# A change to a kernel

A Trainium2 kernel in raw Bass. Each change is traced through the code before it is run; then its result is given, and at the end why.

## The inputs

From the reference program:

~~~python
kernel_name = 'mk_adj_resnorm_d4_adj_r2_419e8f'
~~~

The reference program's inputs, by name, type and shape:

~~~text
x: float32 [64, 128, 256]
adj: float32 [64, 128, 128]
nodemask: bool [64, 128]
L0_gnn_W_qkv: float32 [256, 1536]
L0_gnn_W_out: float32 [512, 256]
L0_gnn_b_out: float32 [256]
L1_gnn_W1: float32 [512, 256]
L1_gnn_b1: float32 [512]
L1_gnn_gamma: float32 [512]
L1_gnn_beta: float32 [512]
L1_gnn_W2: float32 [256, 512]
L1_gnn_b2: float32 [256]
L2_gnn_Wv: float32 [256, 256]
L2_gnn_bv: float32 [256]
L2_gnn_aw: float32 [512, 1]
L2_gnn_ab: float32 [1]
L2_gnn_Wk: float32 [3, 256, 256]
L2_gnn_bk: float32 [3, 256]
L3_gnn_W: float32 [256, 512]
~~~

## The kernel

This version passes the check below. Parts that the changes do not touch are left out, as marked.

~~~python
from contextlib import ExitStack
import concourse.bass as bass
from concourse import mybir
F32 = mybir.dt.float32
F32R = mybir.dt.float32r
BF16 = mybir.dt.bfloat16
U8 = mybir.dt.uint8
ALU = mybir.AluOpType
ACT = mybir.ActivationFunctionType
AX_X = mybir.AxisListType.X
AX_XY = mybir.AxisListType.XY
P = 128
HEADS = 8
DH = 64
# ... lines 15 to 21 left out
def gnn_stack_kernel(nc, x, adj, nodemask, W_qkv, W_out, b_out, W1, b1, gamma, beta, W2, b2,
                     Wv, bv, aw, ab, Wk, bk, W3, out):
    NG, N, D = x.shape
    G = 2
    ITERS = NG // G
    DC = D // P
    INNER = HEADS * DH
    IC = INNER // P
    DHID = W1.shape[0]
    HC = DHID // P
    QKB = 2 * INNER // P
# ... lines 33 to 35 left out
    with ctx:
# ... lines 37 to 40 left out
        def at(name, shape, dt=F32, keep=True):
            size = 1
            for n in shape[1:]:
                size *= n
            size *= {F32: 4, F32R: 4, BF16: 2, U8: 1}[dt]
            t = nc.alloc_sbuf_tensor_at(name, shape, dt, offset=place[0])
            place[0] += (size + 31) // 32 * 32
            assert place[0] <= arena_base + free - 32, (name, place[0])
            return t
        def pair(name, shape):
            return at(name + "_hi", shape, F32R), at(name + "_lo", shape, F32R)
        ident = at("ident", [P, P])
# ... lines 53 to 56 left out
        w2t = pair("w2t", [P, HC, D])
# ... lines 58 to 61 left out
        b1_bc = at("b1_bc", [P, DHID])
# ... lines 63 to 70 left out
        vh = at("vh", [P, G, HEADS, DH])
        z2 = pair("z2", [P, G, D + 2])
        wone = at("wone", [P, G, 2])
# ... lines 74 to 76 left out
        adj_in = at("adj_in", [P, G, P])
        mask_bc8 = at("mask_bc8", [P, G * P], U8)
        work_base = place[0]
        adjTb = at("adjTb", [P, G, P])
        gate = at("gate", [P, G, P])
# ... lines 82 to 94 stand in the diff
        x1 = at("x1", [P, G, D])
        x2 = at("x2", [P, G, D])
        x3 = at("x3", [P, G, D])
        xout = at("xout", [P, G, D])
        resid = at("resid", [P, G, D])
        x1_twice = at("x1_twice", [P, G, D])
# ... lines 101 to 106 stand in the diff
        al = at("al", [P, G, P])
        alT = pair("alT", [P, G, P])
        yv = at("yv", [P, G, D])
        yT = pair("yT", [P, G, D])
        za = at("za", [P, G, D])
        zb = pair("zb", [P, G, D])
        mcol = at("mcol", [P, G])
        cnt = at("cnt", [P, G])
        Be = at("Be", [P, G])
# ... lines 116 to 122 stand in the diff
        rA = at("rA", [P, G])
        neg_max = at("neg_max", [P, G, HEADS])
        row_sum = at("row_sum", [P, G, HEADS])
        rl = at("rl", [P, G, HEADS])
# ... lines 127 to 129 left out
        NORM0, NORMH, NORM1, NORM2, NORM3 = range(5)
        st = at("st", [P, 5, G, 6])
        mv = at("mv", [P, 5, G, 2])
        rs = at("rs", [P, 5, G, 2])
        early_base = place[0]
        adjT = at("adjT", [P, G, P])
        xT0 = pair("xT0", [P, DC, G, P])
        qk = at("qk", [P, QKB, G, P])
# ... lines 138 to 145 left out
        aw_bc = at("aw_bc", [P, 2, D])
        bv_bc = at("bv_bc", [P, D])
        ab_bc = at("ab_bc", [P, 1])
        bk_raw = at("bk_raw", [P, 3, D])
# ... lines 150 to 155 stand in the diff
        bprod = at("bprod", [P, 2, D])
        bsum = at("bsum", [P, 1])
        mask8 = at("mask8", [NG, P], U8)
        maskf = at("maskf", [NG, P])
        assert place[0] <= early_base
        PS = ctx.enter_context(nc.psum_tensor("PS", [P, 8, 512], F32))
        bA, bB, bD, bC, bE, bP, bQ, bR = range(8)
        def sem(name):
            return ctx.enter_context(nc.semaphore(name))
        ld_wqkv, ld_wout, ld_w1, ld_w2, ld_w3, ld_wk, ld_wv, ld_gate, ld_vec, ld_mask, ld_gb = (
            sem(n) for n in ("ld_wqkv", "ld_wout", "ld_w1", "ld_w2", "ld_w3", "ld_wk", "ld_wv", "ld_gate",
                             "ld_vec", "ld_mask", "ld_gb"))
        ident_ok = sem("ident_ok")
# ... lines 169 to 174 stand in the diff
        set_copy = sem("set_copy")
        set_hi = sem("set_hi")
        set_lo = sem("set_lo")
# ... lines 178 to 211 stand in the diff
            def count(self, ins):
                self.n += 1
                ins.then_inc(self.counter, 1)
                return self.n
            def wait(self, n):
                self.eng.wait_ge(self.counter, self.i * self.per_group + n)
            def done(self, ins):
                self.wait(self.count(ins))
        raw = wqkv_raw
        splits = []
        for c in range(DC):
            splits.append((raw[:, c, :, 0:2, :].rearrange("p h t d -> p t h d"), wqk[0][:, c], wqk[1][:, c], None,
                           (ld_wqkv, 16)))
# ... lines 225 to 231 stand in the diff
        for c in range(DC):
            splits.append((PS[:, 4 + c, :].rearrange("p (t o) -> p t o", t=2), w3t[0][:, c], w3t[1][:, c], None,
                           (set_pe, SET_W3)))
        FIRST_FROM_SBUF = len(splits)
        for k in range(2):
            splits.append((wk_raw[:, k], wk01[0][:, :, k, :], wk01[1][:, :, k, :], None, (ld_wk, 48)))
        splits.append((wk_raw[:, 2], wk2[0][:, :, 0:D], wk2[1][:, :, 0:D], None, (ld_wk, 48)))
# ... lines 239 to 245 stand in the diff
        N_SMALL = 3
        xg = x.rearrange("g n d -> n g d")
        ag = adj.rearrange("g n m -> n g m")
        og = out.rearrange("g n d -> n g d")
        mask_rows = nodemask.rearrange("(i g) n -> i (g n)", g=G)
        def set_up_done(eng):
# ... lines 252 to 254 left out
            eng.wait_ge(set_copy, N_COPIES)
# ... lines 256 to 258 left out
        dve_past, pool_past = sem("dve_past"), sem("pool_past")
# ... lines 260 to 263 left out
        def _(sp):
            sp.dma_start(wqkv_raw[:].rearrange("p c h t d -> p c (h t d)"),
                         W_qkv.rearrange("(c p) n -> p c n", p=P)).then_inc(ld_wqkv, 16)
            sp.dma_start(w2_raw[:], W2.rearrange("(c p) n -> p c n", p=P)).then_inc(ld_w2, 16)
            sp.dma_start(w1_raw[:], W1.rearrange("(c p) n -> p c n", p=P)).then_inc(ld_w1, 16)
            sp.dma_start(w3_raw[:], W3.rearrange("(c p) n -> p c n", p=P)).then_inc(ld_w3, 16)
            def load_group(i):
                sp.dma_start(adj_in[:], ag[:, bass.ds(i * G, G), :]).then_inc(a_in, 16)
                sp.dma_start(xin[:], xg[:, bass.ds(i * G, G), :]).then_inc(x_in, 16)
# ... lines 273 to 275 left out
            sp.dma_start(aw_bc[:], aw.rearrange("(t n) a -> t (n a)", t=2).partition_broadcast(P)).then_inc(ld_gate, 16)
            sp.dma_start(bv_bc[:], bv.partition_broadcast(P)).then_inc(ld_gate, 16)
            sp.dma_start(ab_bc[:], ab.partition_broadcast(P)).then_inc(ld_gate, 16)
            sp.dma_start(bk_raw[:], bk.partition_broadcast(P)).then_inc(ld_gate, 16)
            sp.dma_start(wout_raw[:], W_out.rearrange("(c p) n -> p c n", p=P)).then_inc(ld_wout, 16)
            for k in range(3):
                sp.dma_start(wk_raw[:, k], Wk[k].rearrange("(c p) n -> p c n", p=P)).then_inc(ld_wk, 16)
            def used(i):
# ... lines 284 to 290 stand in the diff
                sp.wait_ge(act_gate, i + 1)
                sp.wait_ge(pool_gate, i + 1)
            def store_group(j):
                sp.wait_ge(pool_out, j * G + G)
                sp.dma_start(og[:, bass.ds(j * G, G), :], xout[:]).then_inc(y_out, 16)
# ... lines 296 to 303 left out
            sp.wait_ge(y_out, 16 * ITERS)
        @block.tensor
        def _(pe):
# ... lines 307 to 313 left out
            def set_up():
# ... lines 315 to 320 left out
                last.then_inc(set_pe, 1)
# ... lines 322 to 325 left out
                last.then_inc(set_pe, 1)
                pe.wait_ge(ld_w3, 16)
                for c in range(DC):
                    for t in range(2):
                        for o in range(DC):
                            last = pe.transpose(PS[:, 4 + c, t * D + o * P:t * D + (o + 1) * P],
                                                w3_raw[:, o, t * D + c * P:t * D + (c + 1) * P], ident[:])
                last.then_inc(set_pe, 1)
                pe.wait_ge(set_copy, 1)
# ... lines 335 to 341 stand in the diff
                last.then_inc(set_pe, 1)
                pe.wait_ge(set_maskf, 1)
                pe.transpose(PS[:, bB, 0:NG], maskf[:], ident[0:NG, 0:NG]).then_inc(set_pe, 1)
            def adjT_(i, j):
# ... lines 346 to 350 left out
                last.then_inc(pe_adjT, 1)
            def xT0_(i):
                pe.wait_ge(x_in, i * 16 + 16)
                pe.wait_ge(act_OT, i * G)
                pe.wait_ge(dve_OT, i * G)
# ... lines 356 to 360 left out
            def qk_(i, k):
# ... lines 362 to 377 left out
                last.then_inc(pe_qk, 1)
            def D_(i):
                pe.wait_ge(act_adjT, i + 1)
                pe.wait_ge(dve_ax, i * G)
                pe.wait_ge(dve_HT, i + 1)
                pe.wait_ge(dve_wone, i + 1)
                for g in range(G):
                    last = pe.matmul(PS[:, bA, 2 * g:2 * g + 2], HT[:, g, :], wone[:, g, :], start=True, stop=True)
                last.then_inc(pe_D, 1)
            def v_(i, g):
                for c in range(DC):
# ... lines 389 to 404 stand in the diff
                    pe.wait_ge(act_mrow, i * 2 + 2)
                    pe.wait_ge(act_qk, i * 4 + 4)
                pe.wait_ge(act_v, i * G + t + 1)
                banks = ((bB, bD), (bC, bE))[t]
                for par in range(2):
                    p = par * DH
                    pe.matmul(PS[:, banks[par], :], mrow_l[p:p + DH, t, :],
                              mrow_r[p:p + DH, t:t + 1, :].to_broadcast([DH, HEADS // 2, P]),
                              start=True, stop=False, skip_group_check=True)
                for k in range(HEADS // 2):
                    for par in range(2):
                        p = par * DH
                        last = pe.matmul(PS[:, banks[par], k * P:(k + 1) * P], qk[p:p + DH, k, t, :],
                                         qk[p:p + DH, QKB // 2 + k, t, :], start=False,
# ... lines 419 to 425 stand in the diff
                    last = pe.transpose(PS[:, (bB, bD)[h // 4], (h % 4) * P:(h % 4 + 1) * P], prob[:, t, h, :],
                                        ident[:])
                last.then_inc(pe_PT, 1)
            def PV_(i, t):
                if t == 0:
                    pe.wait_ge(act_exp, i * 2 * G + 2 * G)
                    pe.wait_ge(act_v, i * G + G)
                pe.wait_ge(act_PT, i * G + t + 1)
# ... lines 434 to 440 stand in the diff
                pe.wait_ge(act_OT, i * G + t + 1)
                pe.wait_ge(dve_OT, i * G + t + 1)
                if t == 0:
                    pe.wait_ge(act_PT, i * G + G)
                for k in range(IC):
                    last = mm3(PS[:, (bB, bD)[t], 0:D], both(oT, A, t, k), both(wout, A, k),
                               start=(k == 0), stop=(k == IC - 1))
                last.then_inc(pe_y0, 1)
            def ax_(j, g, n):
                if g == 1 and n is not None:
                    pe.wait_ge(act_adjT, n + 1)
# ... lines 452 to 458 stand in the diff
                pe.wait_ge(act_ax, j * G + g + 1)
                pe.wait_ge(dve_ax, j * G + g + 1)
                for c in range(DC):
                    last = mm3(PS[:, (bR, bP)[g], :], both(axT, A, g, c), both(w1t, A, c),
# ... lines 463 to 482 stand in the diff
                    for g in range(G):
                        last = pe.transpose(PS[:, bR, (c * G + g) * P:(c * G + g + 1) * P],
                                            x2[:, g, c * P:(c + 1) * P], ident[:])
                last.then_inc(pe_xT2, 1)
            def xT3_(j, g):
                pe.wait_ge(dve_x3, j * G + g + 1)
                for c in range(DC):
                    last = pe.transpose(PS[:, (bQ, bR)[g], c * P:(c + 1) * P], x3[:, g, c * P:(c + 1) * P], ident[:])
                last.then_inc(pe_xT3, 1)
            def Z_(j, g, i):
                if g == 0:
                    pe.wait_ge(act_xT2, j + 1)
                    pe.wait_ge(dve_xT2, j + 1)
                elif i is not None:
                    pe.wait_ge(act_AT, i + 1)
# ... lines 498 to 530 left out
            def T3_(j, g):
                pe.wait_ge(pool_aT, j + 1)
                pe.wait_ge(act_za, j * G + g + 1)
                pe.wait_ge(act_zb, j * G + g + 1)
                pe.wait_ge(dve_zb, j * G + g + 1)
                mm3(PS[:, (bQ, bE)[g], 0:D], both(aT, A, g), both(zb, A, g)).then_inc(pe_T3, 1)
            def group(i, j, n):
# ... lines 538 to 544 left out
                if B:
                    h_(j, 1)
                if F:
                    D_(i)
# ... lines 549 to 567 stand in the diff
                    Z_(j, 0, i)
                if F:
                    PT_(i, 1)
                    PV_(i, 0)
                if B:
                    Z_(j, 1, i)
# ... lines 574 to 617 left out
        def _(act):
# ... lines 619 to 622 left out
            copy = ACT.Copy
            def set_up():
# ... lines 625 to 627 left out
                for n, (src, hi, lo, factor, (ready, value)) in enumerate(splits):
# ... lines 629 to 637 left out
                    if factor is None:
                        act.activation(hi, src, copy).then_inc(set_hi, 1)
                    else:
                        act.wait_ge(ld_gb, 32)
                        act.activation(hi, src, copy, scale=factor).then_inc(set_hi, 1)
                move(bw_bc[:], PS[:, bR, 0:D], SET_BW)
                move(mask_c[:], PS[:, bB, 0:NG], SET_MASK)
            def adjT_(i):
                act.wait_ge(pe_adjT, i + 1)
                act.wait_ge(act_adjTb, i)
                act.activation(adjT[:].rearrange("p g n -> p (g n)"), PS[:, bA, 0:G * P], copy).then_inc(act_adjT, 1)
            def xT0_(i):
                act.wait_ge(pe_xT0, i + 1)
# ... lines 651 to 657 stand in the diff
                act.wait_ge(pe_S, i * G)
                act.wait_ge(pool_gate, i)
                for dst, a in ((mrow_l, 0), (mrow_r, 2)):
                    act.activation(dst[:].rearrange("p g n -> p (g n)"), mask_bc8[:], ACT.Identity,
                                   bias=mask_ab[:, a + 1:a + 2], scale=mask_ab[:, a:a + 1]).then_inc(act_mrow, 1)
                act.wait_ge(dve_mcol, i + 1)
                for g in range(G):
                    act.activation(mbc[:, g * P:(g + 1) * P], mask_bc8[:, g * P:(g + 1) * P], copy,
                                   scale=mcol[:, g:g + 1]).then_inc(act_mbc, 1)
            def carry(i):
                act.wait_ge(dve_al, i * G)
                act.wait_ge(pool_aT, i)
                act.activation(adjTb[:], adjT[:], copy).then_inc(act_adjTb, 1)
            def qk_(i, k):
                act.wait_ge(pe_qk, i * 4 + k + 1)
                act.activation(qk[:, 2 * k:2 * k + 2].rearrange("p m g n -> p (m g n)"),
                               PS[:, (bC, bD)[k % 2], :], copy, scale=SCALE if k < 2 else 1.0).then_inc(act_qk, 1)
            def v_(i, g):
# ... lines 676 to 689 stand in the diff
                    last = act.activation(prob[:, t, h, :], PS[:, bank, k * P:(k + 1) * P], ACT.Exp,
                                          bias=neg_max[:, t, h:h + 1], accum_out=row_sum[:, t, h:h + 1])
                    if k == HEADS // 2 - 1:
# ... lines 693 to 700 stand in the diff
                act.activation(oT[0][:, t].rearrange("p k n -> p (k n)"), PS[:, (bC, bE)[t], :], copy).then_inc(act_OT, 1)
            def u_(j, g):
                act.wait_ge(dve_Dn, j + 1)
                act.activation(resid[:, g], bw_bc[:], copy, scale=rA[:, g:g + 1]).then_inc(act_u, 1)
            def x1_(j, g):
                act.wait_ge(dve_x1, j * G + g + 1)
                act.activation(x1_twice[:, g], x1[:, g], copy, scale=2.0).then_inc(act_x1, 1)
            def aT_(j):
                act.wait_ge(pe_T3, j * G)
                act.wait_ge(act_adjTb, j + 1)
                act.activation(aT[0][:], adjTb[:], copy).then_inc(act_aT, 1)
            def ax_(j, g):
                act.wait_ge(pe_ax, j * G + g + 1)
                act.activation(axT[0][:, g].rearrange("p c n -> p (c n)"), PS[:, (bP, bA)[g], 0:D], copy)\
                    .then_inc(act_ax, 1)
            def relu_(j, g):
                act.wait_ge(dve_hb, j * G + g + 1)
                act.activation(hid[:, g], hid[:, g], ACT.Relu).then_inc(act_relu, 1)
            def hT_(j, g):
# ... lines 720 to 725 stand in the diff
            def xT3_(j, g):
                act.wait_ge(pe_xT3, j * G + g + 1)
                act.activation(xT2[0][:, :, g, :], PS[:, (bQ, bR)[g], 0:D].rearrange("p (c n) -> p c n", c=DC), copy)\
                    .then_inc(act_xT3, 1)
            def Z01_(j, g):
                act.wait_ge(pe_Z01, j * G + g + 1)
                act.activation(z01[:, g].rearrange("p t d -> p (t d)"), PS[:, (bP, bR)[g], :], copy)\
                    .then_inc(act_Z01, 1)
            def Z2_(j, g):
                act.wait_ge(pe_Z2, j * G + g + 1)
                act.wait_ge(dve_sj, j * G + g + 1)
                act.activation(z2[0][:, g, 0:D], PS[:, (bQ, bA)[g], 0:D], copy).then_inc(act_Z2, 1)
            def E_(j, g):
                act.wait_ge(pe_si, j * G + g + 1)
# ... lines 740 to 743 left out
            def al_(j, g):
                act.wait_ge(dve_alw, j * G + g + 1)
                act.activation(alT[0][:, g], al[:, g], copy).then_inc(act_al, 1)
            def Y_(j, g):
# ... lines 748 to 753 left out
            def group(i, j, n):
# ... lines 755 to 769 left out
                if F:
                    v_(i, 0)
                    v_(i, 1)
                if B:
# ... lines 774 to 785 stand in the diff
                if F:
                    PT_(i, 0)
                if B:
                    Z01_(j, 0)
# ... lines 790 to 835 left out
        def _(dve):
            def f32(t):
                return t.bitcast(F32)
            def set_up():
                def rows():
                    dve.wait_ge(ld_mask, 16)
# ... lines 842 to 847 stand in the diff
                    dve.wait_ge(set_prod, 3)
                    dve.tensor_reduce(bsum[:], bprod[:], AX_XY, ALU.add).then_inc(set_small, 1)
                    dve.wait_ge(set_small, 1)
                    dve.tensor_tensor(gate_c[:, 0:1], bsum[:], ab_bc[:], ALU.add).then_inc(set_small, 1)
                    dve.tensor_reduce(bk_bc[:], bk_raw[:].rearrange("p k d -> p d k"), AX_X, ALU.add).then_inc(set_small, 1)
                for n, (src, hi, lo, factor, (ready, value)) in enumerate(splits):
                    if n == FIRST_FROM_PSUM:
# ... lines 855 to 860 stand in the diff
                    dve.wait_ge(set_hi, n + 1)
                    dve.wait_ge(ready, value)
                    if factor is None:
                        dve.tensor_tensor(lo, src, f32(hi), ALU.subtract).then_inc(set_lo, 1)
                    else:
                        dve.scalar_tensor_tensor(lo, src, factor, f32(hi), ALU.mult, ALU.subtract).then_inc(set_lo, 1)
            def low_part(lo, src, hi, hi_ready, value, done):
                dve.wait_ge(hi_ready, value)
                dve.tensor_tensor(lo, src, f32(hi), ALU.subtract).then_inc(done, 1)
            def stats(step, src, n, g, done):
                aggregate(step, step.count(dve.bn_stats(st[:, n, g], src)), n, g, done)
            def aggregate(step, counted, n, g, done):
                step.wait(counted)
                settle(dve)
                dve.bn_aggr(mv[:, n, g], st[:, n, g]).then_inc(done, 1)
            def normalise(dst, src, n, g, scale_ready, value, done):
                dve.wait_ge(scale_ready, value)
                dve.tensor_scalar(dst, src, mv[:, n, g, 0:1], rs[:, n, g, 1:2], ALU.subtract, ALU.mult)\
                    .then_inc(done, 1)
            def front(i):
                step = Steps(dve, dve_fstep, i, DVE_FSTEPS)
                counted = {}
                def xT0_():
                    low_part(xT0[1][:].rearrange("p c g n -> p (c g n)"), PS[:, bE, :],
                             xT0[0][:].rearrange("p c g n -> p (c g n)"), act_xT0, i + 1, dve_xT0)
                def incidence():
                    dve.wait_ge(act_adjT, i + 1)
                    dve.tensor_scalar(HT[:], adjT[:], 0.0, None, ALU.not_equal).then_inc(dve_HT, 1)
                    dve.tensor_copy(wone[:, :, 0:1], adjT[:, :, 0:1]).then_inc(dve_wone, 1)
                    dve.tensor_copy(mcol[:], mask_c[:, bass.ds(i * G, G)]).then_inc(dve_mcol, 1)
                def counts():
                    dve.wait_ge(dve_HT, i + 1)
                    step.done(dve.tensor_reduce(cnt[:], HT[:], AX_X, ALU.add))
                    step.done(dve.tensor_scalar(cnt[:], cnt[:], 1.0, None, ALU.max))
# ... lines 895 to 913 stand in the diff
                    dve.tensor_reduce(neg_max[:, t], scores, AX_X, ALU.max, negate=True).then_inc(dve_max, 1)
                def norm_(t, half):
# ... lines 916 to 928 stand in the diff
                def y0_(t):
                    dve.wait_ge(pe_y0, i * G + t + 1)
                    dve.wait_ge(pool_resid0, i + 1)
                    dve.tensor_tensor(ys0[:, t], PS[:, (bB, bD)[t], 0:D], ys0[:, t], ALU.add).then_inc(dve_y0, 1)
                def bn0_(t):
                    dve.wait_ge(dve_y0, i * G + t + 1)
                    counted[t] = step.count(dve.bn_stats(st[:, NORM0, t], ys0[:, t]))
                def mv0_(t):
# ... lines 937 to 943 stand in the diff
                def ax_(g):
                    low_part(axT[1][:, g].rearrange("p c n -> p (c n)"), PS[:, (bP, bA)[g], 0:D],
# ... lines 946 to 957 stand in the diff
                def y1_(g):
# ... lines 959 to 965 stand in the diff
                def xT2_():
                    low_part(xT2[1][:].rearrange("p c g n -> p (c g n)"), PS[:, bR, :],
                             xT2[0][:].rearrange("p c g n -> p (c g n)"), act_xT2, j + 1, dve_xT2)
                def xT3_(g):
                    low_part(xT2[1][:, :, g, :], PS[:, (bQ, bR)[g], 0:D].rearrange("p (c n) -> p c n", c=DC),
                             xT2[0][:, :, g, :], act_xT3, j * G + g + 1, dve_xT3)
                def Z_(g):
                    dve.wait_ge(pe_Z2, j * G + g + 1)
                    step.done(dve.tensor_tensor(sji[:, g, 0:2], PS[:, (bQ, bA)[g], D:D + 2], gate_c[:], ALU.add))
                    dve.tensor_scalar(sji[:, g, 2:3], sji[:, g, 0:1], SLOPE, None, ALU.mult).then_inc(dve_sj, 1)
                def z2_(g):
                    low_part(z2[1][:, g, 0:D], PS[:, (bQ, bA)[g], 0:D], z2[0][:, g, 0:D], act_Z2, j * G + g + 1,
                             dve_Z2)
                def gmax_(g):
                    dve.wait_ge(act_E, j * 2 * G + 2 * g + 2)
                    counted[g] = step.count(dve.tensor_tensor(al[:, g], e1[:, g], e2[:, g], ALU.max))
                def al_(g):
# ... lines 983 to 985 left out
                def all_(g):
# ... lines 987 to 989 left out
                def den_():
# ... lines 991 to 993 left out
                def Y_(g):
# ... lines 995 to 999 left out
                def Yl_():
                    low_part(yT[1][:, 0], yv[:, 0], yT[0][:, 0], act_Y, j * G + 1, dve_Yl)
                def o2_(g):
# ... lines 1003 to 1006 left out
                def y2_(g):
# ... lines 1008 to 1010 left out
                def bn2_(g):
                    step.wait(counted[g])
                    counted[g] = step.count(dve.bn_stats(st[:, NORM2, g], ysb[:, g]))
                def mv2_(g):
                    aggregate(step, counted[g], NORM2, g, dve_mv2)
                def x3_(g):
                    normalise(x3[:, g], ysb[:, g], NORM2, g, pool_rs2, j + 1, dve_x3)
                def deg_():
                    step.done(dve.tensor_scalar(degb[:], degf[:], DEG_EPS, None, ALU.max))
                    step.done(dve.reciprocal(degb[:], degb[:]))
                def zb_(g):
                    dve.wait_ge(act_za, j * G + g + 1)
                    low_part(zb[1][:, g], PS[:, (bP, bA)[g], D:2 * D], zb[0][:, g], act_zb, j * G + g + 1, dve_zb)
                def o3_(g):
                    dve.wait_ge(pe_T3, j * G + g + 1)
                    dve.scalar_tensor_tensor(ysb[:, g], PS[:, (bQ, bE)[g], 0:D], degb[:, g:g + 1], za[:, g],
                                             ALU.mult, ALU.add).then_inc(dve_o3, 1)
# ... lines 1028 to 1041 stand in the diff
                if F:
                    incidence()
                if B:
# ... lines 1045 to 1054 stand in the diff
                    deg_()
                if F:
                    counts()
                    max_(1)
                if B:
                    hT_(1)
                if F:
                    norm_(0, 0)
                if B:
                    y1_(0)
                if F:
                    norm_(0, 1)
                if B:
# ... lines 1068 to 1073 stand in the diff
                    xT2_()
                if F:
                    norm_(1, 1)
                if B:
                    Z_(0)
                    z2_(0)
# ... lines 1080 to 1148 left out
        def _(pool):
# ... lines 1150 to 1188 left out
            def scale(step, n, g, ready, value, graphs=1):
# ... lines 1190 to 1195 left out
            def front(i):
                step = Steps(pool, pool_fstep, i, POOL_FSTEPS)
                def operator():
                    pool.wait_ge(dve_Be, i + 1)
                    settle(pool)
                    for g in range(G):
                        pool.tensor_scalar(BHT[:, g], HT[:, g], Be[:, g:g + 1], None, ALU.mult)\
                            .then_inc(pool_BHT, 1)
                def resid_():
                    pool.wait_ge(x_in, i * 16 + 16)
                    pool.tensor_tensor(ys0[:], xin[:], bout_bc[:].unsqueeze(1).to_broadcast([P, G, D]), ALU.add)\
                        .then_inc(pool_resid0, 1)
                def gate_():
                    pool.wait_ge(act_gate, i + 1)
                    pool.wait_ge(act_mbc, i * G + G)
                    flat = gate[:].rearrange("p g n -> p (g n)")
                    step.done(pool.tensor_tensor(gate[:], gate[:], adj_in[:], ALU.add))
                    pool.tensor_tensor(flat, flat, mbc[:], ALU.mult).then_inc(pool_gate, 1)
                def rs0_(t):
                    scale(step, NORM0, t, dve_mv0, i * G + t + 1).then_inc(pool_rs0, 1)
                return step, operator, resid_, gate_, rs0_
            def back(j):
# ... lines 1218 to 1242 left out
                def Yl_():
# ... lines 1244 to 1247 left out
            def group(i, j, n):
                F, B = i is not None, j is not None
                if F:
                    fstep, operator, fresid_, gate_, rs0_ = front(i)
                if B:
                    bstep, resid_, rsh_, rs1_, rs2_, out_, aT_, z0_, Yl_ = back(j)
# ... lines 1254 to 1293 left out
def kernel(**inputs):
# ... lines 1295 to 1300 left out
    for name in _INS:
# ... lines 1302 to 1305 left out
        args.append(nc.dram_tensor(f"in_{name}_dram", a.shape, _mybir.dt.from_np(a.dtype), kind="ExternalInput").ap())
    shape = tuple(inputs["x"].shape)
    args.append(nc.dram_tensor("out_0_dram", shape, _mybir.dt.float32, kind="ExternalOutput").ap())
# ... lines 1309 to 1311 left out
~~~

## The check

Each version is built for the chip and then run in the instruction-level simulator with its race detector on. The run must end, and the outputs must be finite and agree with the reference within bounds. A version can fail by a data race, a semaphore race, a deadlock, NaN or inf, wrong values, a read of memory that it has not written, or a refusal by the build. The simulator fills memory that was never written with NaN and refuses most reads of bytes that still belong to an earlier tile.

## Change 1, to the kernel above

~~~diff
--- before.py
+++ after.py
@@ -82,13 +82,11 @@
         aT = pair("aT", [P, G, P])
         HT = at("HT", [P, G, P])
         BHT = at("BHT", [P, G, P])
-        DHn = at("DHn", [P, G, P])
-        DHT = at("DHT", [P, G, P])
-        AT = at("AT", [P, G, P])
+        hbh = at("hbh", [P, G, P])
         mbc = at("mbc", [P, G * P])
         xT2 = pair("xT2", [P, DC, G, P])
         prob = at("prob", [P, 2, HEADS, P])
-        probT = at("probT", [P, HEADS, P])
+        probT = at("probT", [P, G, HEADS, P])
         oT = pair("oT", [P, G, IC, P])
         ys0 = at("ys0", [P, G, D])
         ysb = at("ysb", [P, G, D])
@@ -101,6 +99,7 @@
         axT = pair("axT", [P, G, DC, P])
         hid = at("hid", [P, G, DHID])
         hT = pair("hT", [P, G, HC, P])
+        hw = at("hw", [P, G, D])
         z01 = at("z01", [P, G, 2, D])
         e1 = at("e1", [P, G, P])
         e2 = at("e2", [P, G, P])
@@ -116,7 +115,6 @@
         degf = at("degf", [P, G])
         degb = at("degb", [P, G])
         dcol = at("dcol", [P, G, 2])
-        dpos = at("dpos", [P, G])
         dsafe = at("dsafe", [P, G])
         drec = at("drec", [P, G])
         Dn = at("Dn", [P, G])
@@ -150,6 +148,8 @@
         gamma_c = at("gamma_c", [P, HC])
         beta_c = at("beta_c", [P, HC])
         beta_bc = at("beta_bc", [P, HC, P])
+        gamma_bc = at("gamma_bc", [P, HC, P])
+        w2c = at("w2c", [P, HC, D])
         w2T_raw = at("w2T_raw", [P, HC, D])
         prod = at("prod", [P, 2, DC, D])
         wji = at("wji", [P, 2, DC])
@@ -169,6 +169,7 @@
         pool_const = sem("pool_const")
         set_maskf = sem("set_maskf")
         set_beta = sem("set_beta")
+        set_w2c = sem("set_w2c")
         set_prod = sem("set_prod")
         set_wji = sem("set_wji")
         set_pe = sem("set_pe")
@@ -178,34 +179,34 @@
         set_pool_lo = sem("set_pool_lo")
         set_small = sem("set_small")
         x_in, a_in, m_in, y_out = (sem(n) for n in ("x_in", "a_in", "m_in", "y_out"))
-        (pe_adjT, pe_xT0, pe_qk, pe_D, pe_v, pe_DHT, pe_AT, pe_S, pe_PT, pe_OT, pe_y0) = (
-            sem("pe_" + n) for n in ("adjT", "xT0", "qk", "D", "v", "DHT", "AT", "S", "PT", "OT", "y0"))
-        (act_adjT, act_xT0, act_gate, act_qk, act_v, act_DHT, act_AT, act_exp, act_PT, act_OT,
+        (pe_adjT, pe_xT0, pe_qk, pe_D, pe_v, pe_AT, pe_S, pe_PT, pe_OT, pe_y0) = (
+            sem("pe_" + n) for n in ("adjT", "xT0", "qk", "D", "v", "AT", "S", "PT", "OT", "y0"))
+        (act_adjT, act_xT0, act_gate, act_qk, act_v, act_AT, act_exp, act_PT, act_OT,
          act_adjTb, act_mrow, act_mbc) = (
-            sem("act_" + n) for n in ("adjT", "xT0", "gate", "qk", "v", "DHT", "AT", "exp", "PT", "OT",
+            sem("act_" + n) for n in ("adjT", "xT0", "gate", "qk", "v", "AT", "exp", "PT", "OT",
                                         "adjTb", "mrow", "mbc"))
-        (dve_xT0, dve_HT, dve_wone, dve_mcol, dve_Be, dve_Dn, dve_DH, dve_max, dve_attn, dve_OT, dve_y0, dve_mv0,
-         dve_deg, dve_x1) = (sem("dve_" + n) for n in ("xT0", "HT", "wone", "mcol", "Be", "Dn", "DH", "max", "attn", "OT",
+        (dve_xT0, dve_HT, dve_wone, dve_mcol, dve_Be, dve_Dn, dve_dcol, dve_max, dve_attn, dve_OT, dve_y0, dve_mv0,
+         dve_deg, dve_x1) = (sem("dve_" + n) for n in ("xT0", "HT", "wone", "mcol", "Be", "Dn", "dcol", "max", "attn", "OT",
                                                        "y0", "mv0", "deg", "x1"))
         (pool_resid0, pool_BHT, pool_gate, pool_rs0) = (
             sem("pool_" + n) for n in ("resid0", "BHT", "gate", "rs0"))
-        (pe_ax, pe_h, pe_hT, pe_y1, pe_xT2, pe_Z01, pe_Z2, pe_si, pe_T1, pe_T2, pe_xT3, pe_Z3, pe_T3) = (
-            sem("pe_" + n) for n in ("ax", "h", "hT", "y1", "xT2", "Z01", "Z2", "si", "T1", "T2", "xT3", "Z3", "T3"))
-        (act_ax, act_relu, act_hT, act_xT2, act_Z01, act_Z2, act_E, act_Y, act_xT3, act_za, act_zb,
+        (pe_ax, pe_h, pe_hT, pe_hw, pe_y1, pe_xT2, pe_Z01, pe_Z2, pe_si, pe_T1, pe_T2, pe_xT3, pe_Z3, pe_T3) = (
+            sem("pe_" + n) for n in ("ax", "h", "hT", "hw", "y1", "xT2", "Z01", "Z2", "si", "T1", "T2", "xT3", "Z3", "T3"))
+        (act_ax, act_relu, act_hT, act_hw, act_xT2, act_Z01, act_Z2, act_E, act_Y, act_xT3, act_za, act_zb,
          act_u, act_aT, act_x1, act_al) = (
-            sem("act_" + n) for n in ("ax", "relu", "hT", "xT2", "Z01", "Z2", "E", "Y", "xT3", "za", "zb", "u",
+            sem("act_" + n) for n in ("ax", "relu", "hT", "hw", "xT2", "Z01", "Z2", "E", "Y", "xT3", "za", "zb", "u",
                                         "aT", "x1", "al"))
         (dve_ax, dve_hb, dve_mvh, dve_hT, dve_mv1, dve_xT2, dve_Z2, dve_sj, dve_al, dve_Y, dve_Yl, dve_o2,
-         dve_mv2, dve_xT3, dve_zb, dve_o3, dve_mv3, dve_hn, dve_x2, dve_x3,
+         dve_mv2, dve_xT3, dve_zb, dve_o3, dve_mv3, dve_x2, dve_x3,
          dve_alw) = (
             sem("dve_" + n) for n in ("ax", "hb", "mvh", "hT", "mv1", "xT2", "Z2", "sj", "al", "Y", "Yl", "o2",
-                                      "mv2", "xT3", "zb", "o3", "mv3", "hn", "x2", "x3",
+                                      "mv2", "xT3", "zb", "o3", "mv3", "x2", "x3",
                                       "alw"))
         (pool_resid1, pool_rsh, pool_rs1, pool_rs2, pool_aT, pool_z0, pool_Yl, pool_out) = (
             sem("pool_" + n) for n in ("resid1", "rsh", "rs1", "rs2", "aT", "z0", "Yl", "out"))
         dve_fstep, dve_bstep, pool_fstep, pool_bstep = (
             sem(n) for n in ("dve_fstep", "dve_bstep", "pool_fstep", "pool_bstep"))
-        DVE_FSTEPS, DVE_BSTEPS, POOL_FSTEPS, POOL_BSTEPS = 7 + 3 * G, 4 + 9 * G, 1 + G, 1 + 5 * G
+        DVE_FSTEPS, DVE_BSTEPS, POOL_FSTEPS, POOL_BSTEPS = 5 + 3 * G, 4 + 9 * G, 1 + G, 1 + 5 * G
         class Steps:
             def __init__(self, eng, counter, i, per_group):
                 self.eng, self.counter, self.i, self.per_group, self.n = eng, counter, i, per_group, 0
@@ -225,7 +226,7 @@
         for c in range(DC):
             splits.append((raw[:, c, :, 2, :], wv[0][:, c].rearrange("p (h d) -> p h d", h=HEADS),
                            wv[1][:, c].rearrange("p (h d) -> p h d", h=HEADS), None, (ld_wqkv, 16)))
-        SET_W2T, SET_W1, SET_W3, SET_BW, SET_MASK = 1, 2, 3, 4, 5
+        SET_W2T, SET_W1, SET_W3, SET_CM, SET_BW, SET_MASK = 1, 2, 3, 4, 5, 6
         FIRST_FROM_PSUM = len(splits)
         for c in range(DC):
             splits.append((PS[:, 2 + c, :], w1t[0][:, c], w1t[1][:, c], None, (set_pe, SET_W1)))
@@ -239,7 +240,7 @@
         FIRST_DERIVED = len(splits)
         splits.append((wout_raw[:], wout[0][:], wout[1][:], MIX, (ld_wout, 16)))
         for k in range(HC):
-            splits.append((w2T_raw[:, k], w2t[0][:, k], w2t[1][:, k], gamma_c[:, k:k + 1], (set_copy, 1)))
+            splits.append((w2c[:, k], w2t[0][:, k], w2t[1][:, k], None, (set_w2c, k + 1)))
         splits.append((wji[:].rearrange("p t c -> p c t"), wk2[0][:, :, D:], wk2[1][:, :, D:], None, (set_wji, 1)))
         N_SPLITS = len(splits)
         N_COPIES = 3
@@ -284,7 +285,6 @@
                 sp.wait_ge(pe_adjT, i + 1)
                 sp.wait_ge(pe_xT0, i + 1)
                 sp.wait_ge(dve_deg, i + 1)
-                sp.wait_ge(dve_DH, i * G + G)
                 sp.wait_ge(pool_resid0, i + 1)
                 sp.wait_ge(act_mbc, i * G + G)
                 sp.wait_ge(act_mrow, i * 2 + 2)
@@ -335,7 +335,11 @@
                 pe.wait_ge(set_hi, FIRST_FROM_SBUF)
                 pe.wait_ge(set_lo, FIRST_FROM_SBUF)
                 group(None, None, 0)
-                pe.wait_ge(set_beta, 1)
+                pe.wait_ge(set_beta, 2)
+                for k in range(HC):
+                    last = pe.matmul(PS[:, bP, 0:D], gamma_bc[:, k, :], w2T_raw[:, k, :],
+                                     start=(k == 0), stop=(k == HC - 1))
+                last.then_inc(set_pe, 1)
                 for k in range(HC):
                     last = pe.matmul(PS[:, bR, 0:D], beta_bc[:, k, :], w2T_raw[:, k, :],
                                      start=(k == 0), stop=(k == HC - 1))
@@ -389,16 +393,11 @@
                     last = mm3(PS[:, (bB, bE)[g], :], both(xT0, A, c, g), both(wv, A, c),
                                start=(c == 0), stop=(c == DC - 1))
                 last.then_inc(pe_v, 1)
-            def DHT_(i):
-                pe.wait_ge(dve_DH, i * G + G)
-                for g in range(G):
-                    last = pe.transpose(PS[:, bA, g * P:(g + 1) * P], DHn[:, g, :], ident[:])
-                last.then_inc(pe_DHT, 1)
             def AT_(i):
-                pe.wait_ge(act_DHT, i + 1)
+                pe.wait_ge(dve_dcol, i + 1)
                 pe.wait_ge(pool_BHT, i * G + G)
                 for g in range(G):
-                    last = pe.matmul(PS[:, bA, g * P:(g + 1) * P], BHT[:, g, :], DHT[:, g, :], start=True, stop=True)
+                    last = pe.matmul(PS[:, bA, g * P:(g + 1) * P], BHT[:, g, :], HT[:, g, :], start=True, stop=True)
                 last.then_inc(pe_AT, 1)
             def S_(i, t):
                 if t == 0:
@@ -419,7 +418,7 @@
                                          stop=(k == HEADS // 2 - 1), skip_group_check=True)
                 last.then_inc(pe_S, 1)
             def PT_(i, t):
-                pe.wait_ge(dve_attn, i * G + t + 1)
+                pe.wait_ge(dve_attn, 2 * (i * G + t + 1))
                 if t == 1:
                     pe.wait_ge(act_PT, i * G + 1)
                 for h in range(HEADS):
@@ -434,7 +433,7 @@
                 for k in range(HEADS // 2):
                     for par in range(2):
                         last = pe.matmul(PS[par * DH:(par + 1) * DH, (bC, bE)[t], k * P:(k + 1) * P],
-                                         vh[:, t, 2 * k + par, :], probT[:, par * (HEADS // 2) + k, :],
+                                         vh[:, t, 2 * k + par, :], probT[:, t, par * (HEADS // 2) + k, :],
                                          start=True, stop=True)
                 last.then_inc(pe_OT, 1)
             def W_(i, t):
@@ -452,7 +451,7 @@
                 pe.wait_ge(dve_x1, j * G + g + 1)
                 pe.wait_ge(act_AT, j + 1)
                 for c in range(DC):
-                    last = pe.matmul(PS[:, (bP, bA)[g], c * P:(c + 1) * P], x1[:, g, c * P:(c + 1) * P], AT[:, g, :],
+                    last = pe.matmul(PS[:, (bP, bA)[g], c * P:(c + 1) * P], x1[:, g, c * P:(c + 1) * P], hbh[:, g, :],
                                      start=True, stop=True)
                 last.then_inc(pe_ax, 1)
             def h_(j, g):
@@ -463,20 +462,22 @@
                                start=(c == 0), stop=(c == DC - 1))
                 last.then_inc(pe_h, 1)
             def hT_(j, g):
-                pe.wait_ge(dve_hn, j * G + g + 1)
+                pe.wait_ge(act_relu, j * G + g + 1)
                 if g == 0:
                     pe.wait_ge(dve_o3, j * G)
                 for k in range(HC):
-                    last = pe.matmul(PS[:, (bQ, bR)[g], k * P:(k + 1) * P], hid[:, g, k * P:(k + 1) * P], AT[:, g, :],
-                                     start=True, stop=True)
+                    last = pe.transpose(PS[:, (bQ, bR)[g], k * P:(k + 1) * P], hid[:, g, k * P:(k + 1) * P], ident[:])
                 last.then_inc(pe_hT, 1)
-            def y1_(j, g):
+            def hw_(j, g):
                 pe.wait_ge(act_hT, j * G + g + 1)
                 pe.wait_ge(dve_hT, j * G + g + 1)
                 for k in range(HC):
                     last = mm3(PS[:, (bP, bQ)[g], 0:D], both(hT, A, g, k), both(w2t, A, k),
                                start=(k == 0), stop=(k == HC - 1))
-                last.then_inc(pe_y1, 1)
+                last.then_inc(pe_hw, 1)
+            def y1_(j, g):
+                pe.wait_ge(act_hw, j * G + g + 1)
+                pe.matmul(PS[:, (bR, bP)[g], 0:D], hbh[:, g, :], hw[:, g, :], start=True, stop=True).then_inc(pe_y1, 1)
             def xT2_(j):
                 pe.wait_ge(dve_x2, j * G + G)
                 for c in range(DC):
@@ -549,19 +550,20 @@
                     v_(i, 0)
                     v_(i, 1)
                     S_(i, 0)
-                    DHT_(i)
                 if B:
                     hT_(j, 0)
                 if F:
                     S_(i, 1)
                 if B:
                     hT_(j, 1)
-                if F:
-                    AT_(i)
+                if B:
+                    hw_(j, 0)
+                    hw_(j, 1)
                 if B:
                     y1_(j, 0)
                     y1_(j, 1)
                 if F:
+                    AT_(i)
                     PT_(i, 0)
                 if B:
                     xT2_(j)
@@ -651,7 +653,7 @@
                 act.activation(xT0[0][:].rearrange("p c g n -> p (c g n)"), PS[:, bE, :], copy).then_inc(act_xT0, 1)
             def gate_(i):
                 act.wait_ge(a_in, i * 16 + 16)
-                act.wait_ge(dve_attn, i * G)
+                act.wait_ge(dve_attn, i * 2 * G)
                 act.activation(gate[:], adj_in[:], ACT.Exp, scale=-1.0).then_inc(act_gate, 1)
             def mask_(i):
                 act.wait_ge(m_in, i * 16 + 16)
@@ -676,14 +678,12 @@
                 act.wait_ge(pe_v, i * G + g + 1)
                 act.activation(vh[:, g], PS[:, (bB, bE)[g], :].rearrange("p (h d) -> p h d", h=HEADS), copy)\
                     .then_inc(act_v, 1)
-            def DHT_(i):
-                act.wait_ge(pe_DHT, i + 1)
-                act.activation(DHT[:].rearrange("p g n -> p (g n)"), PS[:, bA, 0:G * P], copy).then_inc(act_DHT, 1)
             def AT_(i):
                 act.wait_ge(pe_AT, i + 1)
-                act.activation(AT[:].rearrange("p g n -> p (g n)"), PS[:, bA, 0:G * P], copy).then_inc(act_AT, 1)
+                act.activation(hbh[:].rearrange("p g n -> p (g n)"), PS[:, bA, 0:G * P], copy).then_inc(act_AT, 1)
             def exp_(i, t):
                 act.wait_ge(dve_max, i * G + t + 1)
+                act.wait_ge(pe_PT, i * G)
                 for h in range(HEADS):
                     bank = ((bB, bD), (bC, bE))[t][h // (HEADS // 2)]
                     k = h % (HEADS // 2)
@@ -693,8 +693,7 @@
                         last.then_inc(act_exp, 1)
             def PT_(i, t):
                 act.wait_ge(pe_PT, i * G + t + 1)
-                act.wait_ge(pe_OT, i * G + t)
-                act.activation(probT[:].rearrange("p (b k) n -> p b (k n)", b=2), PS[:, bB:bD + 1, :], copy)\
+                act.activation(probT[:, t].rearrange("p (b k) n -> p b (k n)", b=2), PS[:, bB:bD + 1, :], copy)\
                     .then_inc(act_PT, 1)
             def OT_(i, t):
                 act.wait_ge(pe_OT, i * G + t + 1)
@@ -720,6 +719,10 @@
                 act.wait_ge(pe_hT, j * G + g + 1)
                 act.activation(hT[0][:, g].rearrange("p k n -> p (k n)"), PS[:, (bQ, bR)[g], :], copy)\
                     .then_inc(act_hT, 1)
+            def hw_(j, g):
+                act.wait_ge(pe_hw, j * G + g + 1)
+                act.wait_ge(pool_rsh, j * G + g + 1)
+                act.activation(hw[:, g], PS[:, (bP, bQ)[g], 0:D], copy, scale=rs[:, NORMH, g, 1:2]).then_inc(act_hw, 1)
             def xT2_(j):
                 act.wait_ge(pe_xT2, j + 1)
                 act.activation(xT2[0][:].rearrange("p c g n -> p (c g n)"), PS[:, bR, :], copy).then_inc(act_xT2, 1)
@@ -774,12 +777,15 @@
                     aT_(j)
                     hT_(j, 0)
                 if F:
-                    DHT_(i)
                     exp_(i, 0)
                 if B:
                     hT_(j, 1)
                 if F:
                     exp_(i, 1)
+                if B:
+                    hw_(j, 0)
+                    hw_(j, 1)
+                if F:
                     AT_(i)
                 if B:
                     xT2_(j)
@@ -842,6 +848,14 @@
                     dve.tensor_scalar(maskf[:], mask8[:], 1.0, None, ALU.mult).then_inc(set_maskf, 1)
                     dve.wait_ge(ld_gb, 32)
                     dve.tensor_copy(beta_bc[:], beta_c[:].unsqueeze(2).to_broadcast([P, HC, P])).then_inc(set_beta, 1)
+                    dve.tensor_scalar(gamma_bc[:], gamma_c[:].unsqueeze(2).to_broadcast([P, HC, P]), -1.0 / DHID, None,
+                                      ALU.mult).then_inc(set_beta, 1)
+                def centre():
+                    dve.wait_ge(set_pe, SET_CM)
+                    dve.wait_ge(set_copy, 1)
+                    for k in range(HC):
+                        dve.scalar_tensor_tensor(w2c[:, k], w2T_raw[:, k], gamma_c[:, k:k + 1], PS[:, bP, 0:D], ALU.mult,
+                                                 ALU.add).then_inc(set_w2c, 1)
                 def gate_vectors():
                     dve.wait_ge(set_prod, 2)
                     dve.tensor_reduce(wji[:], prod[:], AX_X, ALU.add).then_inc(set_wji, 1)
@@ -855,6 +869,7 @@
                         rows()
                     if n == FIRST_DERIVED:
                         group(None, None, 0)
+                        centre()
                         gate_vectors()
                     if FIRST_FROM_SBUF <= n < FIRST_DERIVED:
                         continue
@@ -895,19 +910,16 @@
                     dve.reciprocal(Be[:], cnt[:]).then_inc(dve_Be, 1)
                     dve.wait_ge(a_in, i * 16 + 16)
                     dve.tensor_reduce(degf[:], adj_in[:], AX_X, ALU.add).then_inc(dve_deg, 1)
+                def dcol_():
+                    dve.wait_ge(pe_D, i + 1)
+                    dve.tensor_copy(dcol[:].rearrange("p g t -> p (g t)"), PS[:, bA, 0:2 * G]).then_inc(dve_dcol, 1)
                 def Dn_():
-                    dve.wait_ge(pe_D, i + 1)
-                    step.done(dve.tensor_copy(dcol[:].rearrange("p g t -> p (g t)"), PS[:, bA, 0:2 * G]))
-                    dve.tensor_scalar(dpos[:], dcol[:, :, 0], 0.0, None, ALU.is_gt).then_inc(dve_fstep, 1)
-                    step.n += 1
+                    dve.wait_ge(dve_dcol, i + 1)
                     step.done(dve.tensor_scalar(dsafe[:], dcol[:, :, 0], TINY, None, ALU.max))
                     step.done(dve.reciprocal(drec[:], dsafe[:]))
-                    step.done(dve.tensor_tensor(Dn[:], drec[:], dpos[:], ALU.mult))
+                    step.done(dve.scalar_tensor_tensor(Dn[:], dcol[:, :, 0], 0.0, drec[:], ALU.is_gt, ALU.mult))
                     dve.wait_ge(act_u, i * G)
                     dve.tensor_tensor(rA[:], Dn[:], dcol[:, :, 1], ALU.mult).then_inc(dve_Dn, 1)
-                    for g in range(G):
-                        dve.tensor_scalar(DHn[:, g], adj_in[:, g], 0.0, Dn[:, g:g + 1], ALU.not_equal, ALU.mult)\
-                            .then_inc(dve_DH, 1)
                 def max_(t):
                     dve.wait_ge(pe_S, i * G + t + 1)
                     scores = (PS[:, bB:bD + 1, :], PS[:, bC:bE + 1, :])[t].rearrange("p b (h n) -> p (b h) n", n=P)
@@ -916,13 +928,11 @@
                     hs = slice(half * (HEADS // 2), (half + 1) * (HEADS // 2))
                     dve.wait_ge(act_exp, i * 2 * G + 2 * t + half + 1)
                     step.done(dve.reciprocal(rl[:, t, hs], row_sum[:, t, hs]))
-                    if t == 0 and half == 0:
-                        dve.wait_ge(pool_gate, i + 1)
+                    dve.wait_ge(pool_gate, i + 1)
                     for h in range(hs.start, hs.stop):
                         last = dve.scalar_tensor_tensor(prob[:, t, h, :], prob[:, t, h, :], rl[:, t, h:h + 1], gate[:, t],
                                                         ALU.mult, ALU.add)
-                    if half == 1:
-                        last.then_inc(dve_attn, 1)
+                    last.then_inc(dve_attn, 1)
                 def OT_(t):
                     low_part(oT[1][:, t].rearrange("p k n -> p (k n)"), PS[:, (bC, bE)[t], :],
                              oT[0][:, t].rearrange("p k n -> p (k n)"), act_OT, i * G + t + 1, dve_OT)
@@ -937,7 +947,7 @@
                     aggregate(step, counted[t], NORM0, t, dve_mv0)
                 def x1_(t):
                     normalise(x1[:, t], ys0[:, t], NORM0, t, pool_rs0, i * G + t + 1, dve_x1)
-                return step, xT0_, incidence, counts, Dn_, max_, norm_, OT_, y0_, bn0_, mv0_, x1_
+                return step, xT0_, incidence, counts, dcol_, Dn_, max_, norm_, OT_, y0_, bn0_, mv0_, x1_
             def back(j):
                 step = Steps(dve, dve_bstep, j, DVE_BSTEPS)
                 counted = {}
@@ -946,12 +956,12 @@
                              axT[0][:, g].rearrange("p c n -> p (c n)"), act_ax, j * G + g + 1, dve_ax)
                 def hb_(g):
                     dve.wait_ge(pe_h, j * G + g + 1)
-                    dve.tensor_tensor(hid[:, g], PS[:, (bR, bP)[g], :], b1_bc[:], ALU.add).then_inc(dve_hb, 1)
+                    dve.wait_ge(dve_Dn, j + 1)
+                    dve.scalar_tensor_tensor(hid[:, g], PS[:, (bR, bP)[g], :], Dn[:, g:g + 1], b1_bc[:], ALU.mult, ALU.add)\
+                        .then_inc(dve_hb, 1)
                 def hstats_(g):
                     dve.wait_ge(act_relu, j * G + g + 1)
                     stats(step, hid[:, g], NORMH, g, dve_mvh)
-                def hn_(g):
-                    normalise(hid[:, g], hid[:, g], NORMH, g, pool_rsh, j * G + g + 1, dve_hn)
                 def hT_(g):
                     low_part(hT[1][:, g].rearrange("p k n -> p (k n)"), PS[:, (bQ, bR)[g], :],
                              hT[0][:, g].rearrange("p k n -> p (k n)"), act_hT, j * G + g + 1, dve_hT)
@@ -959,7 +969,8 @@
                     dve.wait_ge(pe_y1, j * G + g + 1)
                     dve.wait_ge(pool_resid1, j * G + g + 1)
                     dve.wait_ge(pool_out, j * G)
-                    step.done(dve.tensor_tensor(ysb[:, g], PS[:, (bP, bQ)[g], 0:D], resid[:, g], ALU.add))
+                    step.done(dve.scalar_tensor_tensor(ysb[:, g], PS[:, (bR, bP)[g], 0:D], Dn[:, g:g + 1], resid[:, g],
+                                                       ALU.mult, ALU.add))
                     stats(step, ysb[:, g], NORM1, g, dve_mv1)
                 def x2_(g):
                     normalise(x2[:, g], ysb[:, g], NORM1, g, pool_rs1, j * G + g + 1, dve_x2)
@@ -1028,14 +1039,14 @@
                     dve.wait_ge(dve_o3, j * G + g + 1)
                     step.done(dve.scalar_tensor_tensor(ysb[:, g], ysb[:, g], 0.0, x3[:, g], ALU.max, ALU.add))
                     stats(step, ysb[:, g], NORM3, g, dve_mv3)
-                return (step, ax_, hb_, hstats_, hn_, hT_, y1_, x2_, xT2_, xT3_, Z_, z2_, gmax_, al_, all_, den_, Y_, Yl_, o2_, y2_, bn2_, mv2_, x3_, deg_, zb_,
+                return (step, ax_, hb_, hstats_, hT_, y1_, x2_, xT2_, xT3_, Z_, z2_, gmax_, al_, all_, den_, Y_, Yl_, o2_, y2_, bn2_, mv2_, x3_, deg_, zb_,
                         o3_)
             def group(i, j, n):
                 F, B, L = i is not None, j is not None, n is not None
                 if F:
-                    fstep, _, incidence, counts, Dn_, max_, norm_, fOT_, y0_, bn0_, mv0_, x1_ = front(i)
-                if B:
-                    (bstep, ax_, hb_, hstats_, hn_, hT_, y1_, x2_, xT2_, xT3_, Z_, z2_, gmax_, al_, all_, den_, Y_, Yl_, o2_, y2_, bn2_, mv2_, x3_, deg_, zb_,
+                    fstep, _, incidence, counts, dcol_, Dn_, max_, norm_, fOT_, y0_, bn0_, mv0_, x1_ = front(i)
+                if B:
+                    (bstep, ax_, hb_, hstats_, hT_, y1_, x2_, xT2_, xT3_, Z_, z2_, gmax_, al_, all_, den_, Y_, Yl_, o2_, y2_, bn2_, mv2_, x3_, deg_, zb_,
                      o3_) = back(j)
                 if B:
                     hb_(0)
@@ -1045,10 +1056,8 @@
                     hb_(1)
                     hstats_(0)
                     hstats_(1)
-                    hn_(0)
-                    hn_(1)
-                if F:
-                    Dn_()
+                if F:
+                    dcol_()
                     max_(0)
                 if B:
                     hT_(0)
@@ -1068,6 +1077,8 @@
                     y1_(1)
                     x2_(0)
                     x2_(1)
+                if F:
+                    Dn_()
                 if F:
                     norm_(1, 0)
                 if B:
~~~

### Trace

1. Hunks in order.
 - Buffers: DHn, DHT, AT and dpos go. hbh, hw, gamma_bc and w2c come, and probT gains a G axis.
 - Semaphores: set_w2c, dve_dcol and the pe_/act_hw pair come. The DHT, DH and hn ones go. DVE_FSTEPS becomes 5 + 3*G.
 - Set-up: SET_CM = 4 is put in, moving BW to 5 and MASK to 6. The w2t splits read w2c. PE adds a gamma matmul into bP, and set_beta is awaited at 2.
 - SP: the dve_DH wait goes.
 - PE: AT_ multiplies BHT by HT, PT_ waits on doubled dve_attn, PV_ reads probT[:, t], ax_ reads hbh, hT_ transposes raw hid, hw_ is new in bP/bQ, and y1_ moves to bR/bP. AT_ now follows y1_.
 - ACT: AT_ writes hbh, exp_ waits on pe_PT, PT_ loses its pe_OT wait, hw_ scales by rs.
 - DVE: centre, dcol_, a later Dn_, norm_ increments per half, and hb_ and y1_ multiply by Dn.

2. Algebra. Before, AT[m,n] = sum_e BHT[e,m]·HT[e,n]·Dn[n]. Now hbh lacks Dn[n]. In `ax_` the output column is n, and h_ puts n on partitions, so `Dn[:, g:g + 1]` in hb_ restores the factor before b1 and ReLU. In y1_ the output partition of `hbh[:, g, :]` as lhsT is n, and Dn is applied there too. resid keeps its own rA = Dn·dcol1. hbh is symmetric, so its orientation does not matter. The values agree.

3. LayerNorm folding. gamma_bc[h,p] = -gamma[h]/512, so bP holds -(1/512)·sum_h gamma·W2T in every row. w2c = gamma·W2T + bP. Then hid @ w2c = sum (hid - mean)·gamma·W2T, and rs[...,1:2] in ACT hw_ supplies 1/std, the same column that normalise used. The per-row scale comes before the hbh product, which is the right place. hid is no longer centred before the split multiply, but the high and low parts are retained, so the added rounding is small.

4. Does set-up order hold? PE increments set_pe: W2T 1, W1 2, W3 3, CM 4, BW 5, mask 6, matching the constants. CM writes bank 5, which held W3's c = 1 (`PS[:, 4 + c]`). PE waited set_hi and set_lo at FIRST_FROM_SBUF first, so both readers are finished. gamma_bc is counted by set_beta 2, and w2T_raw by set_copy 1. DVE centre waits set_pe 4 and set_copy 1. It increments set_w2c four times, and split k waits k+1 on both ACT and DVE. CM needs neither a derived split nor centre, so no cycle shows. ACT's placement of its preliminary group is left out.

5. Does scratch overwrite live data? The new scratch is gamma_bc 2048 B and w2c 4096 B. Known work buffers total about 93 KiB and known scratch about 60 KiB, if scratch starts at work_base (that line is left out). The main arena grows by probT 4096 + hw 2048 - 2048 B, about 4 KiB. An estimate near 193 KiB remains below about 208 KiB. The w2c reads are counted by set_hi and set_lo.

6. Step count. counts has 2, Dn_ has dsafe, drec and Dn = 3, norm_ gives 2 per t and bn0_ one per t: 5 + 3·2 = 11. The constant is 11. The fused Dn is (dcol > 0)·drec. A zero dcol gives 0 times a finite reciprocal, as the old multiply did.

7. Is Dn overwritten while needed? Group(1,0): hb_(0), hb_(1), y1_(0) and y1_(1) of j = 0 read Dn(0), then `Dn_()` writes Dn(1). hb_ waits dve_Dn ≥ 1, met in group(0, None). In the last group F is false and Dn stays. For rA, `act_u ≥ i*G` guards the reader. u_(j) needs dve_Dn j+1, from the preceding group, so the later Dn_(i) does not block it. dcol is rewritten only after the previous Dn_ on DVE.

8. Bank bA. D_(i) waits dve_ax i*G. dcol_ reads bA and increments dve_dcol, then AT_(i) waits i+1 and overwrites. Z_(j,1,i) waits act_AT i+1 before using bA. The waits of adjT_ are left out and unchanged, and AT_ stays ahead of Z_. This closes.

9. Banks bP, bQ, bR in PE order. hT_(0) fills bQ and hT_(1) fills bR. The latter waits act_relu 2, implying hb_ has read h in bR and bP. hw_(0) writes bP after that. hw_(1) writes bQ after act_hT and dve_hT ≥ j*2+1, awaited by hw_(0). y1_(0) writes bR after hw_(1) awaited both hT readers at j*2+2. y1_(1) writes bP after act_hw j*2+2, so ACT has read bP. xT2_ waits dve_x2, behind both y1 reads. Z_ then finds all three free.

10. Is hbh overwritten too soon? ACT AT_(i) waits pe_AT i+1. The Trainium skill's tensor page states MATMULs start and complete in program order, so ax_(j) and y1_(j) reads precede that increment. HT(i+1) and BHT(i+1) are written only after pe_adjT of i+1, which follows AT_(i). hw[:, g] of j+1 is written after pe_hw of j+1, behind y1_(j).

11. hn_ removal took away DVE's pool_rsh wait. Could bn_aggr of j+1 overwrite mv while Pool reads it? pool_rsh → ACT hw_ → act_hw → y1_ → pe_y1 → DVE y1_ orders it. rs of j+1 follows mvh of j+1, which needs relu after pe_h of j+1, behind act_hw of j. hid is read by PE transposes before the next pe_h, which hb_ awaits.

12. Attention counts. norm_ gives four increments per group. PT_(i,0) waits 4i+2 and PT_(i,1) waits 4i+4, so both halves of each t are included. gate_ waits 4i. probT[:, t] is reused after pe_PT of the next group, behind PV_ in PE order. bB/bD are read before PT_(i,1) by act_PT.

13. Cycle check, group(1,0). DVE max_(1) and hT_(1) precede norm_(0,0) and y1_(0). ACT exp_(i,1) needs max_(1), then hw_ needs PE hw_, which needs DVE hT_(1). PE y1_ needs act_hw. DVE norm_(0,1), then PT. AT_ needs Be from counts, earlier on DVE. No loop. Pool's order is left out and unchanged.

14. Operands: hb_ and y1_ each have one PSUM tensor input, and DVE and ACT writes go to SBUF. The riskiest new access is y1_(1) writing bP over hw_(0), closed by `pe.wait_ge(act_hw, j * G + g + 1)`. No fault was found, so a pass is forecast. The remaining doubt lies in the omitted lines.

Verdict before the run: it passes the check (chance of passing: 87 in 100).

### Result

The version passed the check.

## Why change 1 passed

A near version deadlocked:

~~~text
DeadlockException: Deadlock detected!
simulate(): machine quiescent with 45 timeline(s) still parked — deadlock:
  core 0 I-1944: parked on SemWait { wait: SyncWait { sync_type: semaphore, id: 133, ant_name: Some("pe_AT"), wait_mode: sem_ge_imm, wait_value: Some(2), wait_reg: None }, receive_overhead_ns: 8 }
  core 0 I-2572: parked on SemWait { wait: SyncWait { sync_type: semaphore, id: 172, ant_name: Some("pe_y1"), wait_mode: sem_ge_imm, wait_value: Some(1), wait_reg: None }, receive_overhead_ns: 11 }
[cut]
~~~

From that version to this one:

~~~diff
--- before.py
+++ after.py
@@ -560,6 +560,4 @@
                     hw_(j, 0)
                     hw_(j, 1)
-                if F:
-                    PT_(i, 0)
                 if B:
                     y1_(j, 0)
@@ -567,4 +565,5 @@
                 if F:
                     AT_(i)
+                    PT_(i, 0)
                 if B:
                     xT2_(j)
~~~

The riskiest place is the PE order around `y1_` and `PT_`. `PT_(i, 0)` waits `dve_attn` at `2 * (i * G + t + 1)`, which is 6 for i = 1, so both `norm_(0, 0)` and `norm_(0, 1)` must have run. DVE is in order and has `y1_(0)` between those two, and `y1_(0)` waits `pe_y1`.

PE therefore has to issue `y1_(j, 0)` before `PT_(i, 0)`. The passing code does: `hw_`, both `y1_` calls, `AT_(i)`, then `PT_(i, 0)`.

The near version put `PT_(i, 0)` ahead of `y1_(j, 0)`. PE then waited on `norm_(0, 1)`, DVE waited in `y1_(0)`, and neither could move. The message fits group (1, 0): one instruction is parked on `pe_y1` at 1, the first `y1_` of j = 0. Another is parked on `pe_AT` at 2, ACT's `AT_` for i = 1, whose producer lay behind the stalled PE. The PE wait on `dve_attn` is likely among the cut lines.

In the passing order ACT's `hw_`, which `y1_` awaits, needs from DVE only earlier work, such as `max_(1)` behind `exp_(i, 1)`, and `hT_(1)` behind PE's `hw_`. Pool's order is partly unprinted. The deciding rule, a circular wait between in-order queues, comes from the code and the message. The near version's run on a chip: not run.

The trace in hindsight. The forecast was right. Step 13 decided it, with the chain through `max_(1)`, `exp_(i, 1)`, `hT_(1)` and `hw_`. It lists DVE's `y1_(0)` between the two norm halves but does not say that `PT_(i, 0)` must therefore follow PE's `y1_(j, 0)`, and step 14 named bP reuse as the riskiest place instead. 

Step 5's space total is an estimate and did not test `assert place[0] <= early_base`; the accepted build settles it. Step 4 left ACT's preliminary group open, step 8 relied on the unprinted waits of `adjT_`, step 10 on the unprinted place of `adjT_`, and step 13 on Pool's order. The pass settles these for the simulated run.

To carry over. When stages of two interleaved groups are reordered on one engine, check every wait against the other engine's in-order queue, including another group's stage placed between the two halves that together meet one semaphore value.
